# A change to a kernel

A Trainium2 kernel in raw Bass. Each change is traced through the code before it is run; then its result is given, and at the end why.

## The inputs

From the reference program:

~~~python
kernel_name = 'mk_gnn_resnorm_d1_gnn_r64_4ea468'
_drawn_inputs = setup_inputs
def setup_inputs(seed: int=0):
    np.random.seed(seed)
    _w = jnp.asarray
    def _rec_inputs():
        import jax
        import jax.numpy as jnp
        _gk = jax.random.key(seed)
        x = -8.776e-05 + 1 * jax.random.normal(jax.random.fold_in(_gk, 1), (100000, 256), jnp.float32)
        src = jax.random.randint(jax.random.fold_in(_gk, 2), (25000,), 0, 100000, jnp.int32)
        dst = jax.random.randint(jax.random.fold_in(_gk, 3), (25000,), 0, 100000, jnp.int32)
        _o = jnp.argsort(dst, stable=True)
        src = src[_o]
        dst = dst[_o]
        return (x, src, dst)
    x, src, dst = _rec_inputs()
    def _L0_gnn_setup():
        import jax, jax.numpy as jnp
        import numpy as np
        N_NODES = 20000
        N_EDGES = 5000
        D = 256
        N_LAYERS = 3
        BN_EPS = 1e-05
        key = jax.random.key(seed)
        ks = jax.random.split(key, 5)
        x = jax.random.normal(ks[0], (N_NODES, D), dtype=jnp.float32)
        src = jax.random.randint(ks[1], (N_EDGES,), 0, N_NODES)
        dst = jax.random.randint(ks[2], (N_EDGES,), 0, N_NODES)
        scale = 1.0 / np.sqrt(D)
        thetas = jax.random.normal(ks[3], (N_LAYERS, D, D), dtype=jnp.float32) * scale
        phis = jax.random.normal(ks[4], (N_LAYERS, D, D), dtype=jnp.float32) * scale
        gammas = jnp.ones((N_LAYERS, D), dtype=jnp.float32)
        betas = jnp.zeros((N_LAYERS, D), dtype=jnp.float32)
        return {'x': x, 'src': src, 'dst': dst, 'thetas': thetas, 'phis': phis, 'gammas': gammas, 'betas': betas}
    _L0_gnn_all = _L0_gnn_setup()
    _L0_gnn_in = {k: v for k, v in _L0_gnn_all.items() if k in ('thetas', 'phis', 'gammas', 'betas')}
    del _L0_gnn_all
    return {'x': x, 'src': src, 'dst': dst, 'L0_gnn_thetas': _L0_gnn_in['thetas'], 'L0_gnn_phis': _L0_gnn_in['phis'], 'L0_gnn_gammas': _L0_gnn_in['gammas'], 'L0_gnn_betas': _L0_gnn_in['betas']}
def setup_inputs(seed=0):
    import zlib
    import numpy as np
    out = dict(_drawn_inputs(seed))
    spreads = {'L0_gnn_gammas': (1.0, 0.2), 'L0_gnn_betas': (0.0, 0.1)}
    factors = {}
    for name, (base, spread) in spreads.items():
        noise = np.random.default_rng([zlib.crc32(name.encode()), seed]).standard_normal(out[name].shape)
        drawn = base * np.exp(spread * noise) if base else spread * noise
        out[name] = jnp.asarray(drawn.astype(out[name].dtype))
    for name, factor in factors.items():
        out[name] = (out[name] * factor).astype(out[name].dtype)
    return out
~~~

## The kernel

This version passes the check below. Parts that the changes do not touch are left out, as marked.

~~~python
import concourse.bass as bass
from concourse import mybir
from contextlib import ExitStack
def loop(engine, count, step, peeled=1):
    head = min(peeled, count - 1)
    for i in range(head):
        step(i, i == 0, False)
    if count - 1 > head:
        with engine.Fori(head, count - 1) as i:
            step(i, False, False)
    step(count - 1, count == 1, True)
class Chain:
    def __init__(self, engine, sem):
        self.engine, self.sem, self.base, self.count, self.per_step = engine, sem, 0, 0, None
    def step(self, i):
        if self.per_step is None and self.count:
            self.per_step = self.count
        self.base = 0 if self.per_step is None else i * self.per_step
        self.count = 0
    def mark(self, instruction):
        self.count += 1
        instruction.then_inc(self.sem, 1)
    def after(self):
        self.engine.wait_ge(self.sem, self.base + self.count)
def gnn_program(nc, x, src, dst, thetas, phis, gammas, betas, out):
    f32, i32 = mybir.dt.float32, mybir.dt.int32
# ... lines 27 to 30 left out
    P = 128
    N, D = x.shape
    E = src.shape[0]
    LAYERS = thetas.shape[0]
    KD = D // P
    EPS = 1e-5
    EP = -(-E // 1024) * 1024
    NT = EP // P
    TC = NT // 2
    G = 4
    GE = G * P
    STEPS = EP // (2 * GE)
    NG = 2 * STEPS
    LOW = 512
    LOW_BITS = 9
    HC = -(-(N + 1) // (2 * LOW))
    HIGHS = 2 * HC
    PAD_KEY = N
    ABSENT = EP
    START_PENALTY = -2e38
    END_PENALTY = -1e30
# ... lines 52 to 59 left out
    REST = N - BLOCKS * BLOCK_ROWS
    RR = max((r for r in range(2, R + 1, 2) if REST % r == 0 and REST // r <= P), default=0)
    assert (REST == 0 or RR) and STEPS > 6 and BLOCK_STEPS > STEPS
    src_row = nc.dram_tensor("src_row", (EP,), f32).ap()
    high_row = nc.dram_tensor("high_row", (EP,), f32).ap()
    position_table = nc.dram_tensor("position_table", (HIGHS * LOW, 1), i32).ap()
# ... lines 66 to 72 stand in the diff
    whole = ExitStack()
    with whole:
        def sb(name, shape, dt, ctx=whole):
            return ctx.enter_context(nc.sbuf_tensor(name, shape, dt))
        def pb(name, shape, dt, ctx=whole):
            return ctx.enter_context(nc.psum_tensor(name, shape, dt))
        sort_signals, sorting_done = [], ExitStack()
        def signal(name):
            sort_signals.append(sorting_done.enter_context(nc.semaphore(name)))
            return sort_signals[-1]
# ... lines 83 to 92 stand in the diff
        bn_b = sb("bn_b", [P, KD], f32)
        gam = sb("gam", [P, KD, LAYERS], f32)
        bet = sb("bet", [P, KD, LAYERS], f32)
        sorting = ExitStack()
        with sorting:
# ... lines 98 to 109 left out
            with ExitStack() as ctx:
# ... lines 111 to 118 left out
                s_raw = whole.enter_context(nc.semaphore("s_raw"))
# ... lines 120 to 123 left out
                s_dve = signal("s_dve")
                s_out = whole.enter_context(nc.semaphore("s_out"))
                s_high = signal("s_high")
                loads = [0]
                with nc.Block() as block:
# ... lines 129 to 198 left out
                    def _(pe):
                        pe.wait_ge(s_const, 1)
                        pe.wait_ge(s_rawf, 1)
                        for which in range(2):
                            for c in range(2):
                                last = nc.tensor.transpose(tp[which][:, c * TC:(c + 1) * TC], rawf[:, which, c, :], ident[0:TC, 0:TC])
                        last.then_inc(s_tp, 1)
            with ExitStack() as ctx:
# ... lines 207 to 211 left out
                base = sb("base", [HC, 2], f32, ctx)
# ... lines 213 to 218 left out
                s_dve = signal("s_dve2")
# ... lines 220 to 224 left out
                        def step(i, first, last):
                            for b in range(2):
                                g = 2 * i + b
                                if not first:
                                    dve.wait_ge(hot_used, g - 1)
                                for j in range(G):
                                    t = G * g + j
                                    nc.vector.tensor_scalar(hot_high[:, b, j, :], iota_high[:], high_col[:, bass.ds(t, 1)], None, ALU.is_equal)
                                    ins = nc.vector.tensor_scalar(hot_low[:, b, j, :], iota_low[:], low_col[:, bass.ds(t, 1)], None, ALU.is_equal)
                                ins.then_inc(hot_ready, 1)
# ... lines 235 to 259 left out
                        def step(i, first, last):
                            for b in range(2):
                                g = 2 * i + b
                                pe.wait_ge(hot_ready, g + 1)
                                for j in range(G):
                                    for c in range(2):
                                        ins = nc.tensor.matmul(counts[c][:, :], hot_high[:, b, j, c * HC:(c + 1) * HC], hot_low[:, b, j, :],
                                                               start=(first and b == 0 and j == 0), stop=(last and b == 1 and j == G - 1),
                                                               skip_group_check=True)
                                ins.then_inc(hot_used, 1)
# ... lines 270 to 279 left out
            with ExitStack() as ctx:
# ... lines 281 to 290 left out
                before = sb("before", [P, 2, G], f32, ctx)
# ... lines 292 to 302 left out
                with nc.Block() as block:
                    @block.sync
                    def _(sp):
                        def step(i, first, last):
                            for b in range(2):
                                g = 2 * i + b
                                if not first:
                                    sp.wait_ge(rows_ready, g - 1)
                                sp.dma_start(highs[:, b, :], high_row[bass.ds(g * GE, GE)].partition_broadcast(HC)).then_inc(highs_in[b], 16)
                                if not first:
                                    sp.wait_ge(keys_used, g - 1)
                                sp.dma_start(keys[:, b, :], src_row[bass.ds(g * GE, GE)].partition_broadcast(P)).then_inc(keys_in[b], 16)
# ... lines 315 to 381 left out
                    def _(dve):
# ... lines 383 to 391 left out
                        def place(behind, b):
# ... lines 393 to 401 left out
                            nc.vector.tensor_tensor(pos[:, b, :], same[:, b, :], before[:, b, :], ALU.add).then_inc(pos_ready, 1)
# ... lines 403 to 430 left out
                    def _(pool):
                        def step(i, first, last):
                            for b in range(2):
                                g = 2 * i + b
                                pool.wait_ge(pos_ready, g + 1)
                                pool.nop(nofuse=True)
                                for j in range(G):
                                    nc.gpsimd.indirect_dma_start(sorted_meta[:, :], bass.IndirectOffsetOnAxis(ap=pos[:, b, j:j + 1], axis=0),
                                                                 row[:, b, j, :], None).then_inc(scattered[b], 16)
                        loop(pool, STEPS, step)
# ... lines 441 to 467 stand in the diff
            prev = sb("prev", [TC, 2, P], f32, ctx)
# ... lines 469 to 475 stand in the diff
                signal(n) for n in ("here_ready", "edge_ready", "pens_ready", "cols_ready", "tp_ready", "s_dve4", "dst_ready", "dst_turned",
                                    "dst_cols")]
            m_in, row_out, shift_in, pens_out, mask_in = [whole.enter_context(nc.semaphore(n))
                                                          for n in ("m_in", "row_out", "shift_in", "pens_out", "mask_in")]
            with nc.Block() as block:
                @block.sync
                def _(sp):
                    sp.dma_start(sm[:].rearrange("t c p m -> t c (p m)"), sorted_meta.rearrange("(c t p) m -> t c (p m)", c=2, p=P)).then_inc(m_in, 16)
                    sp.wait_ge(edge_ready, 1)
                    sp.dma_start(sorted_row[0:1].unsqueeze(0), edge[:, 0:1]).then_inc(row_out, 16)
                    sp.dma_start(sorted_row[EP + 1:EP + 2].unsqueeze(0), edge[:, 1:2]).then_inc(row_out, 16)
                    sp.wait_ge(here_ready, 1)
                    sp.dma_start(sorted_row[1:EP + 1].rearrange("(c t p) -> t c p", c=2, p=P), here[:]).then_inc(row_out, 16)
                    sp.wait_ge(row_out, 48)
# ... lines 490 to 503 stand in the diff
                    nc.vector.tensor_copy(here[:], sm[:, :, :, 0]).then_inc(here_ready, 1)
                    nc.vector.tensor_copy(cols[:, 1, :, :], sm[:, :, :, 1]).then_inc(dst_ready, 1)
# ... lines 506 to 508 left out
                    nc.vector.tensor_copy(gat_dst[:], tp[1][:, :]).then_inc(dst_cols, 1)
                    dve.wait_ge(shift_in, 32)
# ... lines 511 to 520 stand in the diff
                        nc.vector.tensor_copy(to[:], tp[s][:, :])
                @block.tensor
# ... lines 523 to 530 left out
                    turn(0, tp_ready)
                    turn(2, tp_ready)
# ... lines 533 to 540 stand in the diff
                for spent in sort_signals:
                    pool.sem_clear(spent)
        sorting_done.close()
        w_in, w_t, w_ev, sd_ready, var_ready = [whole.enter_context(nc.semaphore(n)) for n in
                                                ("w_in", "w_t", "w_ev", "sd_ready", "var_ready")]
        for layer in range(LAYERS):
            one = layer == 0
            more = layer < LAYERS - 1
            with ExitStack() as ctx:
                L = str(layer)
                w_raw = sb("w_raw" + L, [P, 2, KD, D], f32, ctx)
                w_full = sb("w_full" + L, [P, 2, KD, D], f32, ctx)
                w_high = sb("w_high" + L, [P, 2, KD, D], f32r, ctx)
# ... lines 554 to 561 stand in the diff
                top = sb("top" + L, [P, 2, KD, GE], f32, ctx)
                summ = sb("summ" + L, [P, 2, KD, GE], f32, ctx)
                agg = sb("agg" + L, [P, 2, KD, GE], f32, ctx)
                sq = sb("sq" + L, [P, GE], f32, ctx)
                rows = sb("rows" + L, [P, 2, G, D], f32, ctx)
# ... lines 567 to 640 stand in the diff
                        def store_cols(g, b):
                            sp.wait_ge(agg_ready, 2 * g + 2)
                            sp.dma_start(agg_cols[layer][bass.ds(g, 1), :, :].rearrange("a p f -> p (a f)"),
                                         agg[:, b, :, :].rearrange("p k f -> p (k f)")).then_inc(agg_out[b], 16)
# ... lines 645 to 655 stand in the diff
                                    if more and not first:
                                        store_rows(g - 2, b)
                        loop(sp, STEPS, step)
# ... lines 659 to 662 left out
                        for b in range(2):
                            if more:
                                sp.wait_ge(row_out[b], 16 * STEPS)
                            sp.wait_ge(agg_out[b], 16 * STEPS)
                    @block.tensor
                    def _(pe):
                        pe.wait_ge(w_in, 32 * (layer + 1))
                        for s in range(2):
                            if s == 1:
                                pe.wait_ge(w_ev, 4 * layer + 1)
# ... lines 673 to 681 left out
                        def turn_j(g, i, b, start):
                            pe.wait_ge(j_in[b], 64 * i + 64)
                            if start:
                                pe.wait_ge(w_ev, 4 * layer + 4)
                            else:
                                pe.wait_ge(i_ready if one else j_full, g)
                            turn(fresh, b, j_turned)
                        def turn_i(g, i, b):
# ... lines 690 to 710 stand in the diff
                                pe.wait_ge(row_ready, g)
                            for j in range(G):
                                for k in range(KD):
                                    ins = nc.tensor.transpose(row_ps[:, j, k * P:(k + 1) * P], agg[:, b, k, j * P:(j + 1) * P], ident[:])
                            ins.then_inc(row_turned, 1)
                        for b in range(2):
                            turn_j(b, 0, b, b == 0)
                            if one:
                                turn_i(b, 0, b)
                        def step(i, first, last):
# ... lines 721 to 727 stand in the diff
                                    turn_back(g - 1, 1 - b, first and b == 1)
                                if not last and one:
                                    turn_i(g + 2, i + 1, b)
                        loop(pe, STEPS, step)
                        if more:
                            turn_back(NG - 1, 1, False)
                    @block.scalar
                    def _(act):
# ... lines 736 to 742 stand in the diff
                                nc.scalar.copy(x_high[:, b, 1, :, :], xt_ps[:, :, :]).then_inc(i_high, 1)
                                return
                            for k in range(KD):
                                ins = nc.scalar.activation(x_full[:, b, 0, k, :], xt_ps[:, k, :], ACT.Relu, bias=bn_b[:, k:k + 1], scale=bn_a[:, k:k + 1])
                            ins.then_inc(j_full, 1)
                            act.wait_ge(i_in[b], 16 * i + 16)
                            own_k = own[:, b, :, :].rearrange("p a d -> p (a d)")
                            for k in range(KD):
                                ins = nc.scalar.activation(x_full[:, b, 1, k, :], own_k[:, k * GE:(k + 1) * GE], ACT.Relu, bias=bn_b[:, k:k + 1], scale=bn_a[:, k:k + 1])
# ... lines 752 to 759 stand in the diff
                            for b in range(2):
                                g = 2 * i + b
                                if not last:
                                    columns(g + 2, i + 1, b, False)
                                for m in range(KD):
                                    act.wait_ge(sum_ready, 2 * g + m + 1)
                                    if not first and m == 0:
                                        if more:
                                            act.wait_ge(row_turned, g - 1)
                                        act.wait_ge(agg_out[b], 16 * i)
                                    nc.scalar.activation(agg[:, b, m, :], summ[:, b, m, :], ACT.Relu,
                                                         accum_out=sums[:, 0, m, bass.ds(g, 1)]).then_inc(agg_ready, 1)
                                    act.wait_ge(agg_ready, 2 * g + m + 1)
                                    nc.scalar.activation(sq[:], agg[:, b, m, :], ACT.Square,
                                                         accum_out=sums[:, 1, m, bass.ds(g, 1)]).then_inc(sq_ready, 1)
                        loop(act, STEPS, step)
                        act.wait_ge(var_ready, layer + 1)
                        nc.scalar.activation(stat[:, 3, :], stat[:, 2, :], ACT.Sqrt).then_inc(sd_ready, 1)
                    @block.vector
                    def _(dve):
                        dve.wait_ge(w_t, 2 * layer + 1)
# ... lines 781 to 784 left out
                        dve.wait_ge(w_t, 2 * layer + 2)
                        dve.wait_ge(w_ev, 4 * layer + 1)
                        nc.vector.tensor_tensor(w_full[:, 1, :, :], xt_ps[:, :, 0:D], w_full[:, 0, :, :], ALU.subtract).then_inc(w_ev, 1)
                        dve.wait_ge(w_ev, 4 * layer + 2)
                        nc.vector.tensor_copy(w_high[:], w_full[:]).then_inc(w_ev, 1)
# ... lines 790 to 818 stand in the diff
                                    dve.wait_ge(row_turned, g)
                                    if not first:
                                        dve.wait_ge(row_out[0], 16 * i)
                                    nc.vector.tensor_copy(rows[:, 0, :, :], row_ps[:, :, :]).then_inc(row_ready, 1)
                                elif more and not first:
                                    dve.wait_ge(row_turned, g)
                                    if not (isinstance(i, int) and i < 2):
                                        dve.wait_ge(row_out[1], 16 * (i - 1))
                                    nc.vector.tensor_copy(rows[:, 1, :, :], row_ps[:, :, :]).then_inc(row_ready, 1)
                        loop(dve, STEPS, step, peeled=2)
                        if more:
                            dve.wait_ge(row_turned, NG)
# ... lines 831 to 842 stand in the diff
                        link(nc.vector.tensor_tensor(stat[:, 2, :], stat[:, 0, :], stat[:, 0, :], ALU.mult))
                        link(nc.vector.tensor_tensor(stat[:, 2, :], stat[:, 1, :], stat[:, 2, :], ALU.subtract))
                        nc.vector.tensor_scalar(stat[:, 2, :], stat[:, 2, :], 0.0, EPS, ALU.max, ALU.add).then_inc(var_ready, 1)
                        dve.wait_ge(sd_ready, layer + 1)
# ... lines 847 to 851 left out
        with ExitStack() as ctx:
# ... lines 853 to 859 left out
            own = sb("own_f", [P, 2, KD, GE], f32, ctx)
# ... lines 861 to 863 left out
            idx = sb("idx_f", [P, 2, G], i32, ctx)
# ... lines 865 to 873 left out
            (spread_ready, spread_turned, base_ready, s_dve, added_b, added_f, aggr_b, aggr_f, sd_b, sd_f,
             norm_b, norm_f, y_b, y_f, act_ready, idx_ready) = [whole.enter_context(nc.semaphore(n + "_o")) for n in names]
            x_in, out_done = [[whole.enter_context(nc.semaphore(f"{n}{k}")) for k in range(4)] for n in ("x_in", "out_done")]
            own_in, xs_in, done_out = [[whole.enter_context(nc.semaphore(f"{n}{b}_o")) for b in range(2)]
# ... lines 878 to 893 left out
            with nc.Block() as block:
                @block.sync
                def _(sp):
                    def load(i, k, np_=P, r_=R):
                        if np_ == P and r_ == R:
                            from_ = x_blocks[bass.ds(4 * i + k, 1), :, :].rearrange("a p f -> p (a f)")
                        else:
                            from_ = x[N - REST:N, :].rearrange("(p r) d -> p (r d)", r=RR)
                        sp.dma_start(xin[0:np_, k, 0:r_, :].rearrange("p r d -> p (r d)"), from_).then_inc(x_in[k], 16)
                    def load_own(g, b):
                        sp.dma_start(own[:, b, :, :].rearrange("p k f -> p (k f)"),
                                     agg_cols[LAYERS - 1][bass.ds(g, 1), :, :].rearrange("a p f -> p (a f)")).then_inc(own_in[b], 16)
                    def store(i, k, np_=P, r_=R):
                        sp.wait_ge(y_b, PAIRS * (4 * i + k + 1))
                        if np_ == P and r_ == R:
                            to = out_blocks[bass.ds(4 * i + k, 1), :, :].rearrange("a p f -> p (a f)")
                        else:
                            to = out[N - REST:N, :].rearrange("(p r) d -> p (r d)", r=RR)
# ... lines 912 to 942 left out
                    def step(i, first, last):
                        for b in range(2):
                            g = 2 * i + b
                            if not first:
                                pool.wait_ge(added_f, g - 1)
                                pool.nop(nofuse=True)
                            nc.gpsimd.tensor_copy(idx[:, b, :], gat_src[:, bass.ds(G * g, G)]).then_inc(idx_ready, 1)
                            pool.wait_ge(idx_ready, g + 1)
                            pool.nop(nofuse=True)
                            for j in range(G):
                                nc.gpsimd.indirect_dma_start(xs[:, b, j, :], None, x[:, :],
                                                             bass.IndirectOffsetOnAxis(ap=idx[:, b, j:j + 1], axis=0)).then_inc(xs_in[b], 16)
                    loop(pool, STEPS, step)
                @block.tensor
                def _(pe):
# ... lines 958 to 962 left out
                    def add_block(i, k, np_, r_, start):
                        n = 4 * i + k
                        pe.wait_ge(x_in[k], 16 * i + 16)
                        for q in range(0, r_, 2):
                            if not start:
                                pe.wait_ge(y_b, PAIRS * (n - 2) + q // 2 + 1)
                            to = sum_ps[k % 2][0:np_, q:q + 2, :].rearrange("p r d -> p (r d)")
# ... lines 970 to 986 left out
                    def step(i, first, last, edges, ahead):
                        for k in range(4):
                            add_block(i, k, P, R, first and k < 2)
                            if k % 2 and edges:
                                add_group(i, k // 2, first and k == 1)
# ... lines 992 to 1041 left out
                    def step(i, first, last, edges, ahead):
                        chain.base = set_up + MARKS * (6 * i if edges else 6 * STEPS + 4 * (i - STEPS))
                        chain.count = 0
                        for k in range(4):
                            of_block(i, k, P, R, first and k < 2)
                            if k % 2 and edges:
                                of_group(i, k // 2, first)
# ... lines 1049 to 1079 left out
                    def step(i, first, last, edges, ahead):
                        for k in range(4):
                            of_block(i, k, P, R)
                            if k % 2 and edges:
                                b = k // 2
                                g = 2 * i + b
                                normalise("f", g, b, fin_ps, yf[:, b, :, :], aggr_f, sd_f, norm_f, P, G, None if first else (done_out[b], 16 * i))
                                if ahead:
                                    activate(g + 2, i + 1, b)
                    stages(act, step, lambda k: of_block(BLOCK_STEPS, k, *tail[k]))
        with ExitStack() as ctx:
            SLOTS = max(n for n in range(2, 6) if NG % n == 0)
            yo = sb("yo", [P, SLOTS, G, D], f32, ctx)
            idx = sb("idx_p", [P, SLOTS, G], i32, ctx)
            idx_ready = whole.enter_context(nc.semaphore("idx_ready_p"))
# ... lines 1095 to 1098 left out
                    def step(i, first, last):
                        for b in range(SLOTS):
                            g = SLOTS * i + b
                            if not first:
                                sp.wait_ge(put[b], 64 * i)
                                sp.nop(nofuse=True)
                                sp.wait_ge(yo_in[b], 16 * i)
                            sp.dma_start(yo[:, b, :, :], done_rows[bass.ds(g * GE, GE), :].rearrange("(a p) d -> p a d", p=P)).then_inc(yo_in[b], 16)
# ... lines 1107 to 1142 left out
~~~

## The check

Each version is built for the chip and then run in the instruction-level simulator with its race detector on. The run must end, and the outputs must be finite and agree with the reference within bounds. A version can fail by a data race, a semaphore race, a deadlock, NaN or inf, wrong values, a read of memory that it has not written, or a refusal by the build. The simulator fills memory that was never written with NaN and refuses most reads of bytes that still belong to an earlier tile.

## Change 1, to the kernel above

~~~diff
--- before.py
+++ after.py
@@ -66,7 +66,7 @@
     sorted_meta = nc.dram_tensor("sorted_meta", (EP, 2), i32).ap()
     sorted_row = nc.dram_tensor("sorted_row", (EP + 2,), f32).ap()
     start_row = nc.dram_tensor("start_row", (EP,), bf16).ap()
-    end_row = nc.dram_tensor("end_row", (EP,), bf16).ap()
+    end_row = nc.dram_tensor("end_row", (EP,), f32).ap()
     agg_rows = [nc.dram_tensor(f"agg_rows{l}", (EP + 1, D), f32).ap() for l in range(LAYERS - 1)]
     agg_cols = [nc.dram_tensor(f"agg_cols{l}", (NG, P, KD * GE), f32).ap() for l in range(LAYERS)]
     done_rows = nc.dram_tensor("done_rows", (EP, D), f32).ap()
@@ -83,10 +83,9 @@
         ident = sb("ident", [P, P], f32)
         ones = sb("ones", [P, P], f32)
         ones_bf = sb("ones_bf", [3, P], bf16)
+        ones_r = sb("ones_r", [1, P], f32r)
         gat_src = sb("gat_src", [P, NT], i32)
         gat_dst = sb("gat_dst", [P, NT], i32)
-        ask = sb("ask", [P, 2, G], i32)
-        told = sb("told", [P, 2, G], i32)
         gat_pos = sb("gat_pos", [P, NT], i32)
         put_src = sb("put_src", [P, NT], i32)
         bn_a = sb("bn_a", [P, KD], f32)
@@ -441,27 +440,19 @@
                         for b in range(2):
                             pool.wait_ge(scattered[b], 64 * STEPS)
                             pool.nop(nofuse=True)
-        IN_MASKS, AFTER_LAYER_0, IN_LAYER_1 = [min(n, (STEPS - 2) // 4) for n in (4, 2, 3)]
+        IN_MASKS, AFTER_LAYER_0, IN_LAYER_1 = 8, 4, 6
         LEAD = IN_MASKS + AFTER_LAYER_0 + IN_LAYER_1
-        ask_ready, pos_kept, *pos_in = [whole.enter_context(nc.semaphore(n)) for n in ("ask_ready", "pos_kept", "pos_in0", "pos_in1")]
-        def keep(i, b):
-            nc.gpsimd.wait_ge(pos_in[b], 64 * i + 64)
-            nc.gpsimd.tensor_copy(gat_pos[:, bass.ds(G * (2 * i + b), G)], told[:, b, :]).then_inc(pos_kept, 1)
-        def look_up(i, start=False):
-            for b in range(2):
-                g = 2 * i + b
-                if not start:
-                    keep(i - 1, b)
-                nc.gpsimd.tensor_copy(ask[:, b, :], gat_dst[:, bass.ds(G * g, G)]).then_inc(ask_ready, 1)
-                nc.gpsimd.wait_ge(ask_ready, g + 1)
-                if not start:
-                    nc.gpsimd.wait_ge(pos_kept, g - 1)
+        ASKED = 8
+        pos_in = [whole.enter_context(nc.semaphore(f"pos_in{b}")) for b in range(ASKED)]
+        def look_up(g):
+            if g >= ASKED:
+                nc.gpsimd.wait_ge(pos_in[g % ASKED], 64 * (g // ASKED))
                 nc.gpsimd.nop(nofuse=True)
-                for j in range(G):
-                    nc.gpsimd.indirect_dma_start(told[:, b, j:j + 1], None, position_table[:, :],
-                                                 bass.IndirectOffsetOnAxis(ap=ask[:, b, j:j + 1], axis=0)).then_inc(pos_in[b], 16)
+            for t in range(G * g, G * g + G):
+                nc.gpsimd.indirect_dma_start(gat_pos[:, t:t + 1], None, position_table[:, :],
+                                             bass.IndirectOffsetOnAxis(ap=gat_dst[:, t:t + 1], axis=0)).then_inc(pos_in[g % ASKED], 16)
         layering = ExitStack()
-        mask = sb("mask", [P, EP], bf16, layering)
+        mask = sb("mask", [P, EP + 1], bf16, layering)
         with ExitStack() as ctx:
             sm = sb("sm", [TC, 2, P, 2], i32, ctx)
             here = sb("here", [TC, 2, P], f32, ctx)
@@ -469,7 +460,8 @@
             nxt = sb("nxt", [TC, 2, P], f32, ctx)
             cols = sb("cols", [TC, 3, 2, P], f32, ctx)
             flag = sb("flag", [TC, 2, P], f32, ctx)
-            pen = sb("pen", [TC, 2, 2, P], bf16, ctx)
+            pen = sb("pen", [TC, 2, P], bf16, ctx)
+            pen_end = sb("pen_end", [TC, 2, P], f32r, ctx)
             edge = sb("edge", [1, 2], f32, ctx)
             tp = [pb(f"tq{s}", [P, NT], f32, ctx) for s in range(3)]
             (here_ready, edge_ready, pens_ready, cols_ready, tp_ready, s_dve, dst_ready, dst_turned, dst_cols) = [
@@ -490,14 +482,15 @@
                     sp.dma_start(prev[:], sorted_row[0:EP].rearrange("(c t p) -> t c p", c=2, p=P)).then_inc(shift_in, 16)
                     sp.dma_start(nxt[:], sorted_row[2:EP + 2].rearrange("(c t p) -> t c p", c=2, p=P)).then_inc(shift_in, 16)
                     sp.wait_ge(pens_ready, 1)
-                    sp.dma_start(start_row.rearrange("(c t p) -> t c p", c=2, p=P), pen[:, 0, :, :]).then_inc(pens_out, 16)
-                    sp.dma_start(end_row.rearrange("(c t p) -> t c p", c=2, p=P), pen[:, 1, :, :]).then_inc(pens_out, 16)
+                    sp.dma_start(start_row.rearrange("(c t p) -> t c p", c=2, p=P), pen[:]).then_inc(pens_out, 16)
+                    sp.dma_start(end_row.rearrange("(c t p) -> t c p", c=2, p=P), pen_end[:].bitcast(f32)).then_inc(pens_out, 16)
                     sp.wait_ge(pens_out, 32)
-                    sp.dma_start(mask[:], start_row.partition_broadcast(P)).then_inc(mask_in, 16)
+                    sp.dma_start(mask[:, 0:EP], start_row.partition_broadcast(P)).then_inc(mask_in, 16)
                     sp.wait_ge(mask_in, 16)
                 @block.vector
                 def _(dve):
                     chain = Chain(dve, s_dve)
+                    nc.vector.memset(mask[:, EP:EP + 1], 0.0 if EP > E else START_PENALTY)
                     nc.vector.memset(edge[:, 0:1], -1.0)
                     nc.vector.memset(edge[:, 1:2], float(N + 1)).then_inc(edge_ready, 1)
                     dve.wait_ge(m_in, 16)
@@ -511,10 +504,11 @@
                     chain.mark(nc.vector.tensor_tensor(prev[:], here[:], prev[:], ALU.not_equal))
                     chain.mark(nc.vector.tensor_tensor(nxt[:], here[:], nxt[:], ALU.is_equal))
                     chain.after()
-                    nc.vector.tensor_scalar(pen[:, 0, :, :], prev[:], START_PENALTY, None, ALU.mult)
+                    nc.vector.tensor_scalar(pen[:], prev[:], START_PENALTY, None, ALU.mult)
                     chain.mark(nc.vector.scalar_tensor_tensor(flag[:], here[:], float(N), nxt[:], ALU.is_ge, ALU.max))
                     chain.after()
-                    nc.vector.tensor_scalar(pen[:, 1, :, :], flag[:], END_PENALTY, None, ALU.mult).then_inc(pens_ready, 1)
+                    nc.vector.tensor_copy(ones_r[:], ones[0:1, :])
+                    nc.vector.tensor_scalar(pen_end[:], flag[:], END_PENALTY, None, ALU.mult).then_inc(pens_ready, 1)
                     nc.vector.scalar_tensor_tensor(cols[:, 2, :, :], flag[:], SKIP, here[:], ALU.mult, ALU.add).then_inc(cols_ready, 1)
                     dve.wait_ge(tp_ready, 2)
                     for s, to in ((0, gat_src), (2, put_src)):
@@ -533,8 +527,8 @@
                 @block.gpsimd
                 def _(pool):
                     pool.wait_ge(dst_cols, 1)
-                    for i in range(IN_MASKS):
-                        look_up(i, i == 0)
+                    for g in range(IN_MASKS):
+                        look_up(g)
         with nc.Block() as block:
             @block.gpsimd
             def _(pool):
@@ -554,8 +548,7 @@
                 w_low = sb("w_low" + L, [P, 2, KD, D], f32r, ctx)
                 fresh = sb("fresh" + L, [P, 2, G, D], f32, ctx)
                 own = sb("own" + L, [P, 2, G, D], f32, ctx)
-                idx = sb("idx" + L, [P, 2, 2, G], i32, ctx)
-                pen = sb("pen" + L, [1, 2, GE], bf16, ctx)
+                pen = None if one else sb("pen" + L, [1, 2, GE], f32r, ctx)
                 x_full = None if one else sb("x_full" + L, [P, 2, 2, KD, GE], f32, ctx)
                 x_high = sb("x_high" + L, [P, 2, 2, KD, GE], f32r, ctx)
                 x_low = sb("x_low" + L, [P, 2, 2, KD, GE], f32r, ctx)
@@ -567,74 +560,62 @@
                 sums = sb("sums" + L, [P, 2, KD, NG], f32, ctx)
                 stat = sb("stat" + L, [P, 6, KD], f32, ctx)
                 xt_ps = pb("xt_ps" + L, [P, KD, GE], f32, ctx)
-                y_ps = [pb(f"y_ps{m}" + L, [P, GE], f32, ctx) for m in range(KD)]
-                z_ps = [pb(f"z_ps{m}" + L, [P, GE], f32, ctx) for m in range(KD)]
+                v_ps = [[pb(f"v_ps{b}{m}" + L, [P, GE], f32, ctx) for m in range(KD)] for b in range(2)]
+                y_ps, z_ps = v_ps
                 row_ps = pb("row_ps" + L, [P, G, D], f32, ctx)
-                names = ["idx_ready", "j_turned", "j_high", "j_ready", "i_high", "i_ready", "yz_ready", "sum_ready",
-                         "agg_ready", "sq_ready", "row_turned", "row_ready", "s_dve"] + (["i_turned"] if one else ["j_full", "i_full"])
+                names = ["j_turned", "j_high", "j_ready", "i_high", "i_ready", "v_ready", "z_ready", "scanned", "sum_ready",
+                         "agg_ready", "sq_ready", "row_turned", "row_ready"] + (["i_turned"] if one else ["j_full", "i_full"])
                 signals = [whole.enter_context(nc.semaphore(n + L)) for n in names]
-                (idx_ready, j_turned, j_high, j_ready, i_high, i_ready, yz_ready, sum_ready,
-                 agg_ready, sq_ready, row_turned, row_ready, s_dve) = signals[:13]
+                (j_turned, j_high, j_ready, i_high, i_ready, v_ready, z_ready, scanned, sum_ready,
+                 agg_ready, sq_ready, row_turned, row_ready) = signals[:13]
                 i_turned, (j_full, i_full) = (signals[13], (None, None)) if one else (None, signals[13:])
                 j_in, i_in, pen_in, agg_out, row_out = [[whole.enter_context(nc.semaphore(f"{n}{b}_{L}")) for b in range(2)]
                                                         for n in ("j_in", "i_in", "pen_in", "agg_out", "row_out")]
                 with nc.Block() as block:
                     @block.gpsimd
                     def _(pool):
-                        def gather(i, first, last):
-                            for b in range(2):
-                                g = 2 * i + b
-                                if layer == 1:
-                                    pool.wait_ge(pos_kept, g + 1)
-                                if not first:
-                                    pool.wait_ge(j_turned, g - 1)
-                                    if one:
-                                        pool.wait_ge(i_turned, g - 1)
-                                    pool.nop(nofuse=True)
-                                cols = gat_dst if one else gat_pos
-                                ins = nc.gpsimd.tensor_copy(idx[:, b, 0, :], cols[:, bass.ds(G * g, G)])
+                        def gather(g):
+                            b = g % 2
+                            if layer == 1:
+                                pool.wait_ge(pos_in[g % ASKED], 64 * (g // ASKED) + 64)
+                            if g >= 2:
+                                pool.wait_ge(j_turned, g - 1)
                                 if one:
-                                    ins = nc.gpsimd.tensor_copy(idx[:, b, 1, :], gat_src[:, bass.ds(G * g, G)])
-                                ins.then_inc(idx_ready, 1)
-                                pool.wait_ge(idx_ready, g + 1)
-                                pool.nop(nofuse=True)
-                                from_ = x if one else agg_rows[layer - 1]
+                                    pool.wait_ge(i_turned, g - 1)
+                            pool.nop(nofuse=True)
+                            from_, cols = (x, gat_dst) if one else (agg_rows[layer - 1], gat_pos)
+                            for j in range(G):
+                                t = G * g + j
+                                nc.gpsimd.indirect_dma_start(fresh[:, b, j, :], None, from_[:, :],
+                                                             bass.IndirectOffsetOnAxis(ap=cols[:, t:t + 1], axis=0)).then_inc(j_in[b], 16)
+                            if one:
                                 for j in range(G):
-                                    nc.gpsimd.indirect_dma_start(fresh[:, b, j, :], None, from_[:, :],
-                                                                 bass.IndirectOffsetOnAxis(ap=idx[:, b, 0, j:j + 1], axis=0)).then_inc(j_in[b], 16)
-                                if one:
-                                    for j in range(G):
-                                        nc.gpsimd.indirect_dma_start(own[:, b, j, :], None, x[:, :],
-                                                                     bass.IndirectOffsetOnAxis(ap=idx[:, b, 1, j:j + 1], axis=0)).then_inc(i_in[b], 16)
-                        if layer == 1:
-                            gather(0, True, False)
-                            for i in range(LEAD - IN_LAYER_1, LEAD):
-                                look_up(i)
-                            with pool.Fori(1, STEPS - LEAD + 1) as i:
-                                gather(i, False, False)
-                                look_up(i + LEAD - 1)
-                            for b in range(2):
-                                keep(STEPS - 1, b)
-                            with pool.Fori(STEPS - LEAD + 1, STEPS) as i:
-                                gather(i, False, False)
-                        else:
-                            loop(pool, STEPS, gather)
+                                    t = G * g + j
+                                    nc.gpsimd.indirect_dma_start(own[:, b, j, :], None, x[:, :],
+                                                                 bass.IndirectOffsetOnAxis(ap=gat_src[:, t:t + 1], axis=0)).then_inc(i_in[b], 16)
+                        for g in range(NG):
+                            gather(g)
+                            if layer == 1 and g == 1:
+                                for ahead in range(LEAD - IN_LAYER_1, LEAD):
+                                    look_up(ahead)
+                            if layer == 1 and g >= 1 and g + LEAD - 1 < NG:
+                                look_up(g + LEAD - 1)
                         if one and more:
-                            for i in range(IN_MASKS, LEAD - IN_LAYER_1):
-                                look_up(i)
+                            for g in range(IN_MASKS, LEAD - IN_LAYER_1):
+                                look_up(g)
                     @block.sync
                     def _(sp):
                         sp.dma_start(w_raw[:, 0, :, :], thetas[layer].rearrange("(m o) i -> o m i", o=P)).then_inc(w_in, 16)
                         sp.dma_start(w_raw[:, 1, :, :], phis[layer].rearrange("(m o) i -> o m i", o=P)).then_inc(w_in, 16)
                         def load_pen(g, b):
-                            sp.dma_start(pen[:, b, :], end_row[bass.ds(g * GE, GE)].unsqueeze(0)).then_inc(pen_in[b], 16)
+                            sp.dma_start(pen[:, b, :].bitcast(f32), end_row[bass.ds(g * GE, GE)].unsqueeze(0)).then_inc(pen_in[b], 16)
                         def load_own(g, b):
+                            sp.dma_start(own[:, b, :, :].rearrange("p a d -> p (a d)"),
+                                         agg_cols[layer - 1][bass.ds(g, 1), :, :].rearrange("a p f -> p (a f)")).then_inc(i_in[b], 16)
+                        for b in range(2):
                             if not one:
-                                sp.dma_start(own[:, b, :, :].rearrange("p a d -> p (a d)"),
-                                             agg_cols[layer - 1][bass.ds(g, 1), :, :].rearrange("a p f -> p (a f)")).then_inc(i_in[b], 16)
-                        for b in range(2):
-                            load_own(b, b)
-                            load_pen(b, b)
+                                load_own(b, b)
+                                load_pen(b, b)
                         def store_rows(g, b):
                             sp.wait_ge(row_ready, g + 1)
                             sp.dma_start(agg_rows[layer][bass.ds(g * GE, GE), :].rearrange("(a p) d -> p a d", p=P), rows[:, b, :, :]).then_inc(row_out[b], 16)
@@ -645,11 +626,10 @@
                         def step(i, first, last):
                             for b in range(2):
                                 g = 2 * i + b
-                                if not last:
-                                    if not one:
-                                        sp.wait_ge(i_full, g + 1)
-                                        load_own(g + 2, b)
-                                    sp.wait_ge(yz_ready, 2 * g + 2)
+                                if not last and not one:
+                                    sp.wait_ge(i_full, g + 1)
+                                    load_own(g + 2, b)
+                                    sp.wait_ge(z_ready, 2 * g + 2)
                                     load_pen(g + 2, b)
                                 if not (first and b == 0):
                                     store_cols(g - 1, 1 - b)
@@ -690,21 +670,35 @@
                             pe.wait_ge(i_in[b], 64 * i + 64)
                             pe.wait_ge(j_ready, g + 1)
                             turn(own, b, i_turned)
-                        def products(g, i, b, start):
+                        def product(to, b, s, m, start):
+                            out_m = slice(m * P, (m + 1) * P)
+                            for k in range(KD):
+                                nc.tensor.matmul(to[:, :], w_high[:, s, k, out_m], x_high[:, b, s, k, :], start=(start and k == 0), stop=False)
+                                nc.tensor.matmul(to[:, :], w_high[:, s, k, out_m], x_low[:, b, s, k, :], start=False, stop=False)
+                                ins = nc.tensor.matmul(to[:, :], w_low[:, s, k, out_m], x_high[:, b, s, k, :], start=False,
+                                                       stop=((one and s == 1 or not one and s == 0) and k == KD - 1))
+                            return ins
+                        def products(g, i, b, start, start2):
                             pe.wait_ge(j_ready, g + 1)
+                            if one:
+                                pe.wait_ge(i_ready, g + 1)
+                                for m in range(KD):
+                                    if not start2:
+                                        pe.wait_ge(scanned, 2 * g - 3 + m)
+                                    product(v_ps[b][m], b, 0, m, True)
+                                    product(v_ps[b][m], b, 1, m, False).then_inc(v_ready, 1)
+                                return
+                            for m in range(KD):
+                                if not start:
+                                    pe.wait_ge(scanned, 2 * g - 1 + m)
+                                product(y_ps[m], b, 0, m, True).then_inc(v_ready, 1)
                             pe.wait_ge(i_ready, g + 1)
                             pe.wait_ge(pen_in[b], 16 * i + 16)
                             for m in range(KD):
                                 if not start:
                                     pe.wait_ge(sum_ready, 2 * g - 1 + m)
-                                for s, to in enumerate((y_ps[m], z_ps[m])):
-                                    for k in range(KD):
-                                        out_m = slice(m * P, (m + 1) * P)
-                                        nc.tensor.matmul(to[:, :], w_high[:, s, k, out_m], x_high[:, b, s, k, :], start=(k == 0), stop=False)
-                                        nc.tensor.matmul(to[:, :], w_high[:, s, k, out_m], x_low[:, b, s, k, :], start=False, stop=False)
-                                        nc.tensor.matmul(to[:, :], w_low[:, s, k, out_m], x_high[:, b, s, k, :], start=False,
-                                                         stop=(s == 0 and k == KD - 1))
-                                nc.tensor.matmul(z_ps[m][:, :], ones_bf[0:1, :], pen[:, b, :], start=False, stop=True).then_inc(yz_ready, 1)
+                                product(z_ps[m], b, 1, m, True)
+                                nc.tensor.matmul(z_ps[m][:, :], ones_r[:, :], pen[:, b, :], start=False, stop=True).then_inc(z_ready, 1)
                         def turn_back(g, b, start):
                             pe.wait_ge(agg_ready, 2 * g + 2)
                             if not start:
@@ -721,7 +715,7 @@
                             for b in range(2):
                                 g = 2 * i + b
                                 start = first and b == 0
-                                products(g, i, b, start)
+                                products(g, i, b, start, first)
                                 if not last:
                                     turn_j(g + 2, i + 1, b, False)
                                 if more and not start:
@@ -736,7 +730,7 @@
                         def columns(g, i, b, start2):
                             act.wait_ge(j_turned, g + 1)
                             if not start2:
-                                act.wait_ge(yz_ready, 2 * g - 2)
+                                act.wait_ge(v_ready if one else z_ready, 2 * g - 2)
                             if one:
                                 nc.scalar.copy(x_high[:, b, 0, :, :], xt_ps[:, :, :]).then_inc(j_high, 1)
                                 act.wait_ge(i_turned, g + 1)
@@ -752,8 +746,6 @@
                             ins.then_inc(i_full, 1)
                             act.wait_ge(j_full, g + 1)
                             nc.scalar.copy(x_high[:, b, 0, :, :], x_full[:, b, 0, :, :]).then_inc(j_high, 1)
-                            act.wait_ge(i_full, g + 1)
-                            nc.scalar.copy(x_high[:, b, 1, :, :], x_full[:, b, 1, :, :]).then_inc(i_high, 1)
                         for b in range(2):
                             columns(b, 0, b, True)
                         def step(i, first, last):
@@ -790,29 +782,38 @@
                         dve.wait_ge(w_ev, 4 * layer + 3)
                         nc.vector.tensor_tensor(w_low[:], w_full[:], w_high[:].bitcast(f32), ALU.subtract).then_inc(w_ev, 1)
                         def lows(g, b, start2):
+                            if not one:
+                                dve.wait_ge(i_full, g + 1)
+                                if not start2:
+                                    dve.wait_ge(z_ready, 2 * g - 2)
+                                nc.vector.tensor_copy(x_high[:, b, 1, :, :], x_full[:, b, 1, :, :]).then_inc(i_high, 1)
                             for s, (high, ready) in enumerate(((j_high, j_ready), (i_high, i_ready))):
                                 dve.wait_ge(high, g + 1)
-                                if not start2 and s == 0:
-                                    dve.wait_ge(yz_ready, 2 * g - 2)
+                                if one and not start2 and s == 0:
+                                    dve.wait_ge(v_ready, 2 * g - 2)
                                 full = xt_ps[:, :, :] if one else x_full[:, b, s, :, :]
                                 nc.vector.tensor_tensor(x_low[:, b, s, :, :], full, x_high[:, b, s, :, :].bitcast(f32), ALU.subtract).then_inc(ready, 1)
                         for b in range(2 if one else 1):
                             lows(b, b, True)
-                        chain = Chain(dve, s_dve)
                         def step(i, first, last):
-                            chain.step(i)
                             for b in range(2):
                                 g = 2 * i + b
                                 for m in range(KD):
-                                    dve.wait_ge(yz_ready, 2 * g + m + 1)
-                                    chain.mark(nc.vector.tensor_tensor_scan(top[:, b, m, :], mask[:, bass.ds(g * GE, GE)], y_ps[m][:, :],
-                                                                            top[:, 1 - b, m, GE - 1:GE], ALU.add, ALU.max))
+                                    dve.wait_ge(v_ready, 2 * g + m + 1)
+                                    nc.vector.tensor_tensor_scan(top[:, b, m, :], mask[:, bass.ds(g * GE, GE)], (v_ps[b] if one else y_ps)[m][:, :],
+                                                                 top[:, 1 - b, m, GE - 1:GE], ALU.add, ALU.max).then_inc(scanned, 1)
+                                if not one and not (last and b == 1):
+                                    lows(g + 1, 1 - b, first and b == 0)
+                                for m in range(KD):
                                     if not first:
                                         dve.wait_ge(agg_ready, 2 * g - 3 + m)
-                                    chain.after()
-                                    nc.vector.tensor_tensor(summ[:, b, m, :], z_ps[m][:, :], top[:, b, m, :], ALU.add).then_inc(sum_ready, 1)
-                                    if not one and m == 0 and not (last and b == 1):
-                                        lows(g + 1, 1 - b, first and b == 0)
+                                    dve.wait_ge(scanned, 2 * g + m + 1)
+                                    if one:
+                                        nc.vector.scalar_tensor_tensor(summ[:, b, m, :], mask[:, bass.ds(g * GE + 1, GE)], -1.0, top[:, b, m, :],
+                                                                       ALU.mult, ALU.min).then_inc(sum_ready, 1)
+                                    else:
+                                        dve.wait_ge(z_ready, 2 * g + m + 1)
+                                        nc.vector.tensor_tensor(summ[:, b, m, :], z_ps[m][:, :], top[:, b, m, :], ALU.add).then_inc(sum_ready, 1)
                                 if one and not last:
                                     lows(g + 2, b, False)
                                 if more and b == 1:
@@ -831,12 +832,11 @@
                             dve.wait_ge(row_out[1], 16 * (STEPS - 1))
                             nc.vector.tensor_copy(rows[:, 1, :, :], row_ps[:, :, :]).then_inc(row_ready, 1)
                         dve.wait_ge(sq_ready, 2 * NG)
-                        base_count = chain.base + chain.count
-                        n = [base_count]
+                        n = [2 * NG]
                         def link(ins):
                             n[0] += 1
-                            ins.then_inc(s_dve, 1)
-                            dve.wait_ge(s_dve, n[0])
+                            ins.then_inc(scanned, 1)
+                            dve.wait_ge(scanned, n[0])
                         for s in range(2):
                             link(nc.vector.tensor_reduce(stat[:, s, :], sums[:, s, :, :], AX_X, ALU.add))
                         link(nc.vector.tensor_scalar(stat[:, 0:2, :], stat[:, 0:2, :], 1.0 / N, None, ALU.mult))
~~~

### Trace

1. Hunks in order.
 - `end_row` goes from bf16 to f32.
 - `ones_r` [1,128] f32r is added; `ask` and `told` go.
 - `look_up(g)` now works by group, on eight semaphores `pos_in[g % ASKED]`, with offsets straight from `gat_dst`.
 - `mask` gains column EP. `pen` is split into `pen` (bf16) and `pen_end` (f32r).
 - Layer tiles: `idx` goes, and `pen` exists only for layers 1 and 2, as f32r.
 - PSUM: `v_ps[b][m]`, with `y_ps, z_ps = v_ps`. Semaphores: `v_ready`, `z_ready`, `scanned` replace `yz_ready`, `idx_ready`, `s_dve`.
 - The gather is unrolled over NG groups. Layer 0 adds y and z in one bank, and its ends come from the mask shifted by one.
 - In layers 1 and 2 the i-side `x_high` copy moves from the scalar to the vector engine.
 - The tail `link` counts on `scanned`.

2. Sizes: EP=25600, NT=200, STEPS=25, NG=50, GE=512, KD=2. PSUM per layer: `xt_ps` 4 KiB is 2 banks, four `v_ps` are 4, `row_ps` 4 KiB is 2; 8 banks, as before. SBUF growth is 2 KiB for `pen` and 512 bytes for `ones_r`, less the index tiles, so no sum is needed. Semaphores grow by four: each layer still has 13 names plus one or two, and `signals[13]` still selects the right one.

3. Do the lookups cover every group once? Masks issue 0..7, the end of layer 0 issues 8..11, layer 1 issues 12..17 after gather 1, then `look_up(g + LEAD - 1)` from 18 at g=1 to 49 at g=32. All 50 are covered. `look_up(8)` waits `pos_in[0]` ≥ 64, and `look_up(49)` waits `pos_in[1]` ≥ 384. Gather 49 waits 64*6+64 = 448.

4. Could the other group's increments on one `pos_in` satisfy a wait early? Group g+8 is issued only after `wait_ge(pos_in[g % ASKED], 64 * (g // ASKED))`, with g+8 in place of g, has seen group g's full 64. The partial counts therefore never mix groups. The Trainium skill's DMA page warns of two in-flight DMAs sharing a count; the four within one group share one, but only their full 64 is waited for. Layer 2 has no wait, but the same queue passed all the waits in layer 1.

5. The first eight lookups have no `nop(nofuse=True)` between `pool.wait_ge(dst_cols, 1)` and the first indirect DMA. Is the offset read early? The wait stands on the issuing queue ahead of that DMA, and `gat_dst` is written by the copy that increments `dst_cols`. The DMA page says waits are held on the issuing sequencer before dispatch. The order holds; whether the builder needs the nop is not shown.

6. Gather buffers: g=2 waits `j_turned` ≥ 1, so group 0's `fresh[:, 0]` is consumed; layer 0 also waits `i_turned` ≥ 1 for `own`. At g=49 it waits ≥ 48, group 47 turned. Correct, and `j_in[b]` again holds one group at a time.

7. Mask column EP: `memset(mask[:, EP:EP + 1], 0.0 ...)` since 25600 > 25000. The DMA writes `mask[:, 0:EP]`, disjoint from it, and the block end precedes the layers. The read at g=49 spans 25089..25600, in bounds and written. An odd bf16 offset is element-aligned, which the SBUF page permits.

8. Layer 0 values: at an end the next mask entry is -2e38, so `mult` by -1.0 gives +2e38 and `min` keeps `top`. Elsewhere it gives min(0, top), and Relu makes 0. Pads share one key, so the first pad is a start and ends the last real segment; the last pad sees 0.0 and yields 0, as `END_PENALTY` did. z depends only on the segment's own node, so max(y+z) = max(y)+z. Values agree.

9. Layer 0 PSUM order. `product(..., 0, m, True)` clears the bank at k=0; the s=1 product adds with start=False and ends with stop=True. Reuse waits `scanned` ≥ 2g-3+m: g=2, m=0 gives 1, the scan of group 0; g=49, m=1 gives 96, group 47. `v_ready` reaches 2g+m+1, which the scan awaits. PE writes the other b's banks meanwhile, so no bank is shared.

10. Layers 1 and 2: y waits `scanned` ≥ 2g-1+m, the previous group's scan; z waits `sum_ready` ≥ 2g-1+m, the previous sum. The y group stops at s=0, k=1; the z group stops at the `pen` matmul. `load_pen(g + 2, b)` waits `z_ready` ≥ 2g+2, the last read of that `pen` slot.

11. The moved copy: the vector engine waits `i_full` ≥ g+1, then for reuse `z_ready` ≥ 2g-2, writes `x_high[:, b, 1]` and increments `i_high`; the subtract waits `i_high`. `x_full` is rewritten only after the scalar engine's `z_ready` wait, which follows `i_ready` and so both reads.

12. Cycle in layers 1 and 2? In vector group g, `lows(g + 1)` precedes the sums. It needs columns(g+1), which needs `z_ready` ≥ 2g and `turn_j(g + 1)`, both in PE's group g-1. That z needs `i_ready` from `lows(g - 1)` and the sum of g-2. Scalar order is columns(g+1), then agg(g-1), and columns(g+1) follows agg(g-2), whose sum is done. At g=0 `lows(1)` needs only columns(1), issued up front. No cycle.

13. Cycle in layer 0? `lows(g + 2)` follows the sums of g; columns(g+2) needs `v_ready` ≥ 2g+2 and `turn_j(g + 2)`, which needs `i_ready` ≥ g+2 from the previous trip. `turn_i` comes after `turn_back(g - 1)`, which needs agg(g-1), already summed. It proceeds.

14. Scan carry: group g+1 reads `top[:, b, m, GE-1]` after `wait_ge(scanned, 2 * g + m + 1)`, so same-engine staleness is excluded. The tail starts at n = 100 = 2*NG, matching two scans per group. Whether left-out lines used the layer's `s_dve` cannot be seen.

15. f32r operands: `ones_r` comes from a converting copy; `pen_end` is written as f32r and reaches `pen` through f32 bitcasts, so no DMA casts on the sync queue, which the DMA page reserves for GpSimd. The bytes are already rounded. Whether the builder insists on a rounding producer right before an f32r matmul, the Trainium skill does not say.

16. Weighing: no race, cycle or wrong value was found. The riskiest new access is the f32r `pen` read fed by a bitcast DMA, ordered by `pe.wait_ge(pen_in[b], 16 * i + 16)`; a build refusal there is the main residual doubt. The forecast is a pass.

Verdict before the run: it passes the check (chance of passing: 68 in 100).

### Result

The version passed the check. It also gave the right result on a Trainium2 chip.

## Why change 1 passed

A near version was refused by the build:

~~~text
ValueError: only gpsimd can initiate dmas that cast (dtypes that differ, or float32r to float32r), but attempted to cast in_=AP(tensor=SBTensorHandle(name='pen_end', shape=VecI64([100, 2, 128]), dtype=dt.float32r, base_partition=0, manual_sbuf_range=None, manual_base_name=None, donated_from=None), offset=0, ap=[[256, 100], [128, 2], [1, 128]], const_val=None, runtime_checks=(), dep_tracking_offset=None) to out=AP(tensor=DRamTensorHandle(name='end_row', shape=VecI64([25600]), dtype=dt.float32r, base_partition=0, manual_sbuf_range=None, manual_base_name=None, donated_from=None), offset=0, ap=[[128, 100], [12800, 2], [1, 128]], const_val=None, runtime_checks=(), dep_tracking_offset=None)
[cut]
~~~

From that version to this one:

~~~diff
--- before.py
+++ after.py
@@ -67,5 +67,5 @@
     sorted_row = nc.dram_tensor("sorted_row", (EP + 2,), f32).ap()
     start_row = nc.dram_tensor("start_row", (EP,), bf16).ap()
-    end_row = nc.dram_tensor("end_row", (EP,), f32r).ap()
+    end_row = nc.dram_tensor("end_row", (EP,), f32).ap()
     agg_rows = [nc.dram_tensor(f"agg_rows{l}", (EP + 1, D), f32).ap() for l in range(LAYERS - 1)]
     agg_cols = [nc.dram_tensor(f"agg_cols{l}", (NG, P, KD * GE), f32).ap() for l in range(LAYERS)]
@@ -484,5 +484,5 @@
                     sp.wait_ge(pens_ready, 1)
                     sp.dma_start(start_row.rearrange("(c t p) -> t c p", c=2, p=P), pen[:]).then_inc(pens_out, 16)
-                    sp.dma_start(end_row.rearrange("(c t p) -> t c p", c=2, p=P), pen_end[:]).then_inc(pens_out, 16)
+                    sp.dma_start(end_row.rearrange("(c t p) -> t c p", c=2, p=P), pen_end[:].bitcast(f32)).then_inc(pens_out, 16)
                     sp.wait_ge(pens_out, 32)
                     sp.dma_start(mask[:, 0:EP], start_row.partition_broadcast(P)).then_inc(mask_in, 16)
@@ -609,5 +609,5 @@
                         sp.dma_start(w_raw[:, 1, :, :], phis[layer].rearrange("(m o) i -> o m i", o=P)).then_inc(w_in, 16)
                         def load_pen(g, b):
-                            sp.dma_start(pen[:, b, :], end_row[bass.ds(g * GE, GE)].unsqueeze(0)).then_inc(pen_in[b], 16)
+                            sp.dma_start(pen[:, b, :].bitcast(f32), end_row[bass.ds(g * GE, GE)].unsqueeze(0)).then_inc(pen_in[b], 16)
                         def load_own(g, b):
                             sp.dma_start(own[:, b, :, :].rearrange("p a d -> p (a d)"),
~~~

The easiest place to break was the path of the end penalties. The change makes `pen_end` and `pen` f32r so that `ones_r[:, :]` and `pen[:, b, :]` can feed an f32r matmul, and the penalties travel from `pen_end` to `pen` through DRAM on `sp.dma_start`. The near version declared `end_row` as f32r and moved `pen_end[:]` to it with equal dtypes; the build refused it: "only gpsimd can initiate dmas that cast (dtypes that differ, or float32r to float32r)". The Trainium skill's DMA page states the same rule: a float32r source is read as float32, so a float32r destination always casts, and casting is for GpSimd only.

Three lines keep this version legal: `end_row` is f32, the store reads `pen_end[:].bitcast(f32)`, and the load writes `pen[:, b, :].bitcast(f32)`. Both DMAs are then f32 to f32. The message names the store only; that the unbitcast load would be refused too follows from the rule and is not run. The values reach f32r form when the vector engine writes `pen_end`, and the copies move those bytes unchanged.

The new order in layer 0 is held by `pe.wait_ge(scanned, 2 * g - 3 + m)`, and the lookups by `pool.wait_ge(pos_in[g % ASKED], 64 * (g // ASKED) + 64)`.

The trace in hindsight. Step 15 decided it: it names the f32 bitcasts and the rule that casting DMAs belong to GpSimd, which is what the near version met. Its doubt about an f32r matmul fed by copied bytes is settled for this build, as is the missing nop of step 5 for this run. Step 2 is partly false: "512 bytes for `ones_r`, less the index tiles" leaves out the larger `pen_end`, 2*128*4 = 1024 bytes per partition, half offset by `pen` shrinking from 1024 to 512; the conclusion stands. The layer `pen` grows from 2048 to 4096 bytes, so its 2 KiB is right. Step 14 rested on left-out lines for `s_dve`, step 12 partly on lines left out of the tensor and vector paths.

To carry over. When a tile becomes float32r and is moved by a DMA from the sync queue, check that both ends of each such DMA are viewed as float32, since float32r to float32r counts as a cast that only GpSimd may issue.
